# A change to a kernel

A Trainium2 kernel in raw Bass. Each change is traced through the code before it is run; then its result is given, and at the end why.

## The inputs

From the reference program:

~~~python
kernel_name = 'mk_gps_d1_gnn_r8_1d8c5e'
~~~

The reference program's inputs, by name, type and shape:

~~~text
x: float32 [2500, 1024]
src: int32 [42500]
dst: int32 [42500]
edge_weight: float32 [42500]
L0_gnn_W: float32 [1024, 1024]
L0_mix_Wq: float32 [1024, 1024]
L0_mix_bq: float32 [1024]
L0_mix_Wk: float32 [1024, 1024]
L0_mix_bk: float32 [1024]
L0_mix_Wv: float32 [1024, 1024]
L0_mix_bv: float32 [1024]
L0_mix_weights: float32 [16, 64, 64]
L0_ffn_w_gate: float32 [512, 1024]
L0_ffn_w_up: float32 [512, 1024]
L0_ffn_w_down: float32 [1024, 512]
~~~

## The kernel

This version passes the check below. Parts that the changes do not touch are left out, as marked.

~~~python
import numpy as np
import concourse.bass as bass
from concourse import mybir
F32 = mybir.dt.float32
F32R = mybir.dt.float32r
BF16 = mybir.dt.bfloat16
I32 = mybir.dt.int32
U32 = mybir.dt.uint32
ALU = mybir.AluOpType
ACT = mybir.ActivationFunctionType
AX = mybir.AxisListType
P = 128
NODES = 2500
EDGES = 42500
D = 1024
KT = D // P
INNER = 512
HEADS = 16
HD = D // HEADS
ROWS = 125
TILES = NODES // ROWS
GT = 4
GN = GT * ROWS
GROUPS = TILES // GT
LN_EPS = 1e-5
QUANT_EPS = 1e-5
ROUND = 1.5 * 2.0 ** 23
A_PITCH = 2560
CH_BLOCK = 8
PAIRS = CH_BLOCK // 2
FULL = EDGES // P
TAIL = EDGES - FULL * P
AHEAD = 2
PER_IT = 4
ITERS = 2 * GROUPS
BLOCKS = AHEAD + PER_IT * ITERS
CHUNKS = BLOCKS * CH_BLOCK
ROWS_C = CHUNKS + 2 * CH_BLOCK
assert CHUNKS * P >= EDGES
CT = ROWS_C // 4
SBUF_AT = 16640
SMALL_AT = SBUF_AT
KEYS_AT = SMALL_AT + 4096
W_AT = KEYS_AT + 5 * 4 * ROWS_C
S_AT = W_AT + 2 * 4 * KT * D
E_AT = S_AT + 4 * TILES * D
END_AT = 229368
def split_rows(eng, dst, src, sem):
    cut = 112
    eng.dma_start(dst[0:cut], src[0:cut]).then_inc(sem, 16)
    eng.dma_start(dst[cut:ROWS], src[cut:ROWS]).then_inc(sem, 16)
def layer_kernel(nc, x, src, dst, edge_weight, W, Wq, bq, Wk, bk, Wv, bv, mix_w, w_gate, w_up, w_down, out):
    A = nc.dram_tensor("A_dense", (A_PITCH, A_PITCH), F32).ap()
    key_d = nc.dram_tensor("key_rows", (ROWS_C, P), F32).ap()
    ew_d = nc.dram_tensor("weight_rows", (ROWS_C, P), F32).ap()
    xnT_d = nc.dram_tensor("xnT", (TILES, P, KT, ROWS), F32).ap()
    uT_d = nc.dram_tensor("uT", (2, P, KT, NODES), F32).ap()
    z_d = nc.dram_tensor("z", (NODES, D), F32).ap()
    r_d = nc.dram_tensor("r", (NODES, D), F32).ap()
    wT_d = nc.dram_tensor("ternary", (12, P, D), BF16).ap()
    cursor = {}
    def zone(label, at, end):
        cursor[label] = at
        def put(name, shape, dt=F32):
            size = 2 if dt == BF16 else 4
            here = cursor[label]
            cursor[label] = here + (int(np.prod(shape[1:])) * size + 31) // 32 * 32
            assert cursor[label] <= end, (name, cursor[label], end)
            return nc.alloc_sbuf_tensor_at(name, shape, dt, offset=here)
        return put
# ... lines 71 to 84 left out
    norms = small("norms", [P, 8, 2])
# ... lines 86 to 106 left out
    WH = wz("WH", [P, KT, D], F32R)
    WL = wz("WL", [P, KT, D], F32R)
    w1 = zone("W1", W_AT, S_AT)
    XT = w1("XT", [P, 2, KT, ROWS])
    iedge = w1("iedge", [P, 2, ROWS_C], I32)
    kT_sb = w1("kT_sb", [P, 8, P])
    X = zone("S1", S_AT, E_AT)("X", [P, TILES, D])
# ... lines 114 to 117 left out
    S = zone("S3", S_AT, E_AT)("S", [P, TILES, D])
    e1 = zone("E1", E_AT, END_AT)
    wst = e1("wst", [P, 2, D])
# ... lines 121 to 126 left out
    XN = zone("E1a", at, END_AT)("XN", [P, 2, D])
# ... lines 128 to 135 left out
    xt = e2("xt", [P, 2, KT, ROWS])
    xtH = [e2(f"xtH{i}", [P, KT, ROWS], F32R) for i in range(2)]
    xtL = [e2(f"xtL{i}", [P, KT, ROWS], F32R) for i in range(2)]
    bvb = e2("bvb", [P, D])
    at = cursor["E2"]
    e2a = zone("E2a", at, END_AT)
    uu = e2a("uu", [P, 2, 2, GN])
    e2b = zone("E2b", at, END_AT)
    fwb = e2b("fwb", [P, 2, D])
    fqb = e2b("fqb", [P, 2, D], BF16)
# ... lines 146 to 149 left out
    SH = w3("SH", [P, 2, D], F32R)
    SL = w3("SL", [P, 2, D], F32R)
# ... lines 152 to 156 left out
    AH = [e3(f"AH{i}", [P, GN], F32R) for i in range(2)]
    AL = [e3(f"AL{i}", [P, GN], F32R) for i in range(2)]
# ... lines 159 to 166 left out
    PS = nc.alloc_psum_tensor("PS", [P, 8, 512], F32)
    PS16 = PS[:, :, :].bitcast(BF16)
    def two_banks(slot):
        return PS[:, 2 * slot:2 * slot + 2, :].rearrange("p b n -> p (b n)")
    def by_block(ap):
        return ap.rearrange("p (k n) -> p k n", k=KT)
    def sem(name):
        return nc.alloc_semaphore(name)
    def sems(name, n=2):
        return [sem(f"{name}{i}") for i in range(n)]
    HALF = TILES // 2
    Q_BLOCKS = ITERS * KT // 2
    ZX_END = 32 * (HALF + 1)
# ... lines 180 to 184 left out
    s_tr0 = sem("s_tr0")
# ... lines 186 to 219 left out
    s_norm = sem("s_norm")
# ... lines 221 to 224 left out
    s_q = sems("s_q", 2)
# ... lines 226 to 233 left out
    s_rs = sem("s_rs")
# ... lines 235 to 237 left out
    s_s = sems("s_s", 2)
# ... lines 239 to 241 left out
    s_sq = sems("s_sq", 2)
# ... lines 243 to 249 left out
    s_ut = sems("s_ut", 2)
    s_vc = sem("s_vc")
    s_w2h = sem("s_w2h")
    s_w2l = sem("s_w2l")
# ... lines 254 to 256 left out
    s_wst = sems("s_wst", 2)
    s_wtr = sems("s_wtr", 2)
# ... lines 259 to 266 left out
    s_xth = sems("s_xth", 2)
    s_xtl = sems("s_xtl", 2)
# ... lines 269 to 272 left out
    def product3(o, lh, ll, rh, rl, start, stop):
        nc.tensor.matmul(o, lh, rl, start=start, stop=False)
        nc.tensor.matmul(o, ll, rh, start=False, stop=False)
        return nc.tensor.matmul(o, lh, rh, start=False, stop=stop)
    def edge_pair(dve, pair, uses, block_slot, i):
        slot = i % 2
        row, wrow = (b[:, block_slot, 2 * i * P:(2 * i + 2) * P] for b in (keyrow, ewrow))
        dve.wait_ge(s_pair[slot], uses)
        for c in range(2):
            col = bass.ds(pair * 2 + c, 1)
            nc.vector.scalar_tensor_tensor(junk[:, slot, 2 * c:2 * c + 2, :].rearrange("p a n -> p (a n)"), row,
                                           key[:, col], wrow, ALU.is_equal, ALU.mult, accum_out=wtot[:, col])
        nc.vector.scalar_tensor_tensor(junk[:, slot, 4, :], row[:, 0:P], key[:, bass.ds(pair * 2, 1)],
                                       earlier[:, 1, :], ALU.is_equal, ALU.mult,
                                       accum_out=dup[:, bass.ds(pair * 2, 1)])
        nc.vector.scalar_tensor_tensor(junk[:, slot, 5:7, :].rearrange("p a n -> p (a n)"), row,
                                       key[:, bass.ds(pair * 2 + 1, 1)],
                                       earlier[:, :, :].rearrange("p a n -> p (a n)"), ALU.is_equal, ALU.mult,
                                       accum_out=dup[:, bass.ds(pair * 2 + 1, 1)]).then_inc(s_pair[slot], 1)
    def edge_flags(dve, b):
        for k in range(2):
            dve.wait_ge(s_pair[k], (b + 1) * (PAIRS // 2))
        cols = bass.ds(b * CH_BLOCK, CH_BLOCK)
        nc.vector.tensor_scalar(dup[:, cols], dup[:, cols], 1.0, None, ALU.min).then_inc(s_flags, 1)
    def wait_stage4(eng):
        for i in range(2):
            eng.wait_ge(s_zx[i], 32 * (HALF + 1))
            eng.wait_ge(s_xt[i], 16 * (TILES + 1))
            eng.wait_ge(s_xth[i], TILES + 1 - i)
            eng.wait_ge(s_xtl[i], TILES + 1 - i)
            eng.wait_ge(s_mm[i], TILES)
            eng.wait_ge(s_xout[i], HALF * 16 + 32 * HALF)
            eng.wait_ge(s_fout[i], 16 * 6)
# ... lines 306 to 308 left out
    def _(sp):
# ... lines 310 to 330 left out
        sp.wait_ge(s_kout, 32)
        def load_key_rows(b, slot):
            for buf, dram in ((keyrow, key_d), (ewrow, ew_d)):
                sp.dma_start(buf[:, slot, :], dram[bass.ds(b * CH_BLOCK, CH_BLOCK), :].rearrange("(o c) p -> o (c p)", o=1)
                             .to_broadcast([P, CH_BLOCK * P])).then_inc(s_row[slot], 16)
        for b in range(AHEAD):
            load_key_rows(b, b)
        with sp.Fori(0, TILES // 2) as h:
            for i in range(2):
                sp.wait_ge(s_xev[i], h + 1)
                sp.dma_start(xnT_d[bass.ds(h * 2 + i, 1)].rearrange("o p k r -> (o p) (k r)"),
# ... lines 342 to 344 left out
        def load_group(g):
            sp.dma_start(xg[:, :, :, :].rearrange("p t k r -> p t (k r)"),
                         xnT_d[bass.ds(g * GT, GT)].rearrange("t p k r -> p t (k r)")).then_inc(s_xg, 16)
# ... lines 348 to 352 left out
            for k in range(2):
                sp.wait_ge(s_pair[k], (b + 1) * (PAIRS // 2))
            load_key_rows(b + AHEAD, b)
        def stage2_group(mat, w, g, first):
            it = g + mat * GROUPS
            if first:
                for j in range(2):
                    if mat or j:
                        pass
                    else:
                        sp.wait_ge(s_tr0, 1)
                    sp.dma_start(wst[:, j, :], w[j * P:(j + 1) * P, :]).then_inc(s_wst[j], 16)
            for j in range(KT):
                if first and j + 2 < KT:
                    sp.wait_ge(s_wtr[j % 2], mat * (KT // 2) + j // 2 + 1)
                    sp.dma_start(wst[:, j % 2, :], w[(j + 2) * P:(j + 3) * P, :]).then_inc(s_wst[j % 2], 16)
                if j:
                    out_u(mat, it, g, j - 1)
                elif not first:
                    out_u(mat, it - 1, g - 1, KT - 1)
                elif mat:
                    out_u(mat - 1, it - 1, GROUPS - 1, KT - 1)
                if j == 4:
                    for hl in (s_xgh, s_xgl):
                        sp.wait_ge(hl, it * GT + 2 * GT)
                    load_group((g + 2) % GROUPS)
                if j % 2:
                    b = it * PER_IT + AHEAD + j // 2
                    for k in range(2):
                        sp.wait_ge(s_pair[k], (b + 1) * (PAIRS // 2))
                    load_key_rows(b + AHEAD, (j // 2) % 2)
        def out_u(mat, it, g, j):
            sp.wait_ge(s_uev[j % 2], it * (KT // 2) + j // 2 + 1)
            sp.dma_start(uT_d[mat, :, j, bass.ds(g * GN, GN)], usb[:, j % 2, :]).then_inc(s_uout[j % 2], 16)
        def load_tile(t, i):
            sp.dma_start(xt[:, i].rearrange("p k r -> p (k r)"),
                         xnT_d[bass.ds(t, 1)].rearrange("o p k r -> (o p) (k r)")).then_inc(s_xt[i], 16)
        def load_units(g, j, jj, slot):
            for m in range(2):
                sp.dma_start(uu[:, slot, m, :], uT_d[m, :, bass.ds(j, 1), bass.ds(g * GN, GN)]
                             .rearrange("p o n -> p (o n)")).then_inc(s_ut[slot], 16)
        for mat, w in enumerate((Wq, Wk)):
            stage2_group(mat, w, 0, True)
            with sp.Fori(1, GROUPS) as g:
                stage2_group(mat, w, g, False)
        out_u(1, ITERS - 1, GROUPS - 1, KT - 1)
        for k in range(KT):
            if k >= 2:
                sp.wait_ge(s_w2h, k - 1)
                sp.wait_ge(s_w2l, k - 1)
            sp.dma_start(wst[:, k % 2, :], W[k * P:(k + 1) * P, :]).then_inc(s_wst[k % 2], 16)
            if k == 1:
                for i in range(2):
                    sp.wait_ge(s_uout[i], Q_BLOCKS * 16)
                    sp.wait_ge(s_u[i], Q_BLOCKS)
                    sp.wait_ge(s_sq[i], Q_BLOCKS)
                    sp.wait_ge(s_row[i], 32 * (BLOCKS // 2 + 1))
                    sp.wait_ge(s_pair[i], BLOCKS * PAIRS // 2)
                for i in range(2):
                    sp.wait_ge(s_Azero[i], 8 * A_PITCH // P)
                for i in range(2):
                    load_tile(i, i)
                for i in range(2):
                    load_units(0, i, i, i)
        with sp.Fori(0, TILES // 2) as h:
            for i in range(2):
                sp.wait_ge(s_xth[i], h + 1)
                sp.wait_ge(s_xtl[i], h + 1)
                load_tile((h * 2 + i + 2) % TILES, i)
                u = h * 2 + i + 1
                for jj in range(2):
                    sp.wait_ge(s_s[jj], u)
                    load_units((u // GT) % GROUPS, (u % GT) * 2 + jj, jj, jj)
        sp.wait_ge(s_w2h, KT)
        sp.wait_ge(s_w2l, KT)
        for j in range(KT):
            if j >= 2:
                sp.wait_ge(s_wtr[j % 2], KT + j // 2)
            sp.dma_start(wst[:, j % 2, :], Wv[j * P:(j + 1) * P, :]).then_inc(s_wst[j % 2], 16)
            if j == 1:
                sp.dma_start(bvb[:, :], bv.rearrange("(o n) -> o n", o=1).to_broadcast([P, D])).then_inc(s_bv, 16)
        for i in range(2):
            sp.wait_ge(s_wtr[i], KT + KT // 2)
            sp.wait_ge(s_ut[i], 32 * (TILES + 1))
            sp.wait_ge(s_s[i], TILES)
        def load_x(t, i):
            split_rows(sp, zx[:, i, :], x[bass.ds(t * ROWS, ROWS), :], s_zx[i])
        def load_rows(n):
            f, a = divmod(n % 12, 4)
            if f < 2:
                rows = (w_gate, w_up)[f][a * P:(a + 1) * P, :]
                sp.dma_start(fwb[:, n % 2, :], rows).then_inc(s_fw[n % 2], 16)
            else:
                rows = w_down[2 * a * P:2 * (a + 1) * P, :].rearrange("(b p) n -> p b n", p=P)
                sp.dma_start(fwb[:, n % 2, :].rearrange("p (b n) -> p b n", b=2), rows).then_inc(s_fw[n % 2], 16)
# ... lines 448 to 482 left out
        def load_A(s, g, i):
            sp.dma_start(Araw[:, i, :], A[bass.ds(s * ROWS, P), bass.ds(g * GN, GN)]).then_inc(s_Ar[i], 16)
# ... lines 485 to 497 left out
        def load_r(t, i):
            split_rows(sp, rt[:, i, :], r_d[bass.ds(t * ROWS, ROWS), :], s_zx[i])
# ... lines 500 to 511 left out
    def _(pool):
# ... lines 513 to 532 left out
        for i in range(A_PITCH // P):
            if i >= 2:
                pool.wait_ge(s_Azero[i % 2], 16 * (i // 2))
            pool.dma_start(A[i * P:(i + 1) * P, :].rearrange("p (r c) -> p r c", r=4),
                           zeros[:, None, :].to_broadcast([P, 4, A_PITCH // 4])).then_inc(s_Azero[i % 2], 16)
        for i in range(2):
            pool.wait_ge(s_Azero[i], 8 * A_PITCH // P)
# ... lines 540 to 562 left out
        def load_z(g):
            split_rows(pool, zr[:, :, :], z_d[bass.ds(g * GN, GN), :].rearrange("(t r) d -> r t d", r=ROWS), s_zin)
        def store_r(g):
            split_rows(pool, r_d[bass.ds(g * GN, GN), :].rearrange("(t r) d -> r t d", r=ROWS), zr[:, :, :], s_rout)
# ... lines 567 to 582 left out
    def _(act):
# ... lines 584 to 600 left out
        def high_of_group_tile(n_group, t):
            nc.scalar.activation(xgH[:, bass.ds(n_group % 2, 1), :, t * ROWS:(t + 1) * ROWS]
                                 .rearrange("p o k r -> p (o k) r"), xg[:, t], ACT.Copy).then_inc(s_xgh, 1)
# ... lines 604 to 608 left out
        def high_of_rows(mat, j):
            act.wait_ge(s_wtr[j % 2], mat * (KT // 2) + j // 2 + 1)
            nc.scalar.activation(WH[:, :, j * P:(j + 1) * P], by_block(two_banks(j % 2)), ACT.Copy).then_inc(s_wh[j % 2], 1)
        def evacuate_u(it, j):
            m = it * (KT // 2) + j // 2
            act.wait_ge(s_u[j % 2], m + 1)
            act.wait_ge(s_uout[j % 2], m * 16)
            nc.scalar.activation(usb[:, j % 2, :], PS[:, 6 + j % 2, 0:GN], ACT.Copy).then_inc(s_uev[j % 2], 1)
        def stage2_group(mat, g, first):
            it = g + mat * GROUPS
            if first:
                for i in range(2):
                    if mat:
                        act.wait_ge(s_q[i], mat * GROUPS * KT // 2)
                for j in range(2):
                    high_of_rows(mat, j)
            for j in range(KT):
                m = it * (KT // 2) + j // 2
                act.wait_ge(s_q[j % 2], m + 1)
                act.wait_ge(s_u[j % 2], m)
                bias = bqk[:, mat, j:j + 1]
                nc.scalar.activation(qH[:, j % 2, :], PS[:, 4 + j % 2, 0:GN], ACT.Identity, bias=bias)
                nc.scalar.activation(squares[:, j % 2, :], PS[:, 4 + j % 2, 0:GN], ACT.Square, bias=bias,
                                     accum_out=ssq[:, bass.ds(it * KT + j, 1)]).then_inc(s_sq[j % 2], 1)
                if first and j + 2 < KT:
                    high_of_rows(mat, j + 2)
                if j:
                    evacuate_u(it, j - 1)
                elif mat or not first:
                    evacuate_u(it - 1, KT - 1)
                if j == 0:
                    act.wait_ge(s_xg, it * 16 + 32)
                if j < GT:
                    high_of_group_tile(it + 1, j)
        for mat in range(2):
            stage2_group(mat, 0, True)
            with act.Fori(1, GROUPS) as g:
                stage2_group(mat, g, False)
        evacuate_u(ITERS - 1, KT - 1)
        def high_of_tile(i, m):
            act.wait_ge(s_xt[i], m * 16 + 16)
            act.wait_ge(s_mm[i], m)
            nc.scalar.activation(xtH[i][:, :, :], xt[:, i], ACT.Copy).then_inc(s_xth[i], 1)
        act.wait_ge(s_norm, 2)
        nc.scalar.activation(norms[:, 1, :], PS[:, 7, 0:2], ACT.Sqrt).then_inc(s_norm, 1)
        act.wait_ge(s_norm, 6)
        nc.scalar.activation(norms[:, 4, :], norms[:, 3, :], ACT.Exp, scale=-0.5).then_inc(s_norm, 1)
        for k in range(KT):
            act.wait_ge(s_wst[k % 2], 16 * (KT + k // 2 + 1))
            nc.scalar.activation(WH[:, k, :], wst[:, k % 2, :], ACT.Copy).then_inc(s_w2h, 1)
            if k == 0:
                high_of_tile(0, 0)
        act.wait_ge(s_norm, 4)
        act.wait_ge(s_xg, 16 * (ITERS + 2))
        with act.Fori(0, HALF) as h:
            for i in range(2):
                high_of_tile(1 - i, h + i)
                for jj in range(2):
                    act.wait_ge(s_ut[jj], (h * 2 + i) * 32 + 32)
                    for m in range(2):
                        nc.scalar.activation(uu[:, jj, m, :], uu[:, jj, m, :], ACT.Exp,
                                             scale=norms[:, 2, m:m + 1]).then_inc(s_exp[jj], 1)
                act.wait_ge(s_mm[i], h + 1)
                nc.scalar.activation(S[0:ROWS, bass.ds(h * 2 + i, 1), :].rearrange("p o n -> p (o n)"),
                                     two_banks(i)[0:ROWS], ACT.Copy).then_inc(s_supev[i], 1)
        for j in range(KT):
            act.wait_ge(s_wtr[j % 2], KT + j // 2 + 1)
            nc.scalar.activation(WH[:, :, j * P:(j + 1) * P], by_block(two_banks(2 + j % 2)), ACT.Copy).then_inc(s_wh[j % 2], 1)
        with act.Fori(0, 3) as h:
# ... lines 678 to 694 left out
        def high_of_sources(s, i, m):
            act.wait_ge(s_Ar[i], m * 16 + 16)
            act.wait_ge(s_pe5[i], m)
            nc.scalar.activation(AH[i][0:ROWS, :], Araw[0:ROWS, i, :], ACT.Copy)
            nc.scalar.activation(SH[0:ROWS, i, :], S[0:ROWS, bass.ds(s, 1), :].rearrange("p o n -> p (o n)"),
                                 ACT.Copy).then_inc(s_hi5[i], 1)
        def high_of_pair(g, h):
            for i in range(2):
                high_of_sources(h * 2 + i, i, g * HALF + h)
        def deviation(g):
            act.wait_ge(s_rmv, g + 1)
            nc.scalar.activation(std[0:ROWS, 0:GT], group_mv[0:ROWS, :, 1], ACT.Sqrt, bias=eps[0:ROWS, :]).then_inc(s_std, 1)
        def integers(g, d):
            act.wait_ge(s_rq[d % 2], g * (GT // 2) + d // 2 + 1)
            nc.scalar.activation(rq16[0:ROWS, bass.ds(g * GT + d, 1), :].rearrange("p o n -> p (o n)"),
                                 rc[0:ROWS, d % 2, :], ACT.Identity, bias=neg_round[0:ROWS, :]).then_inc(s_rq16[d % 2], 1)
# ... lines 711 to 724 left out
        def transposed_x(i, m):
            act.wait_ge(s_rtr[i], m + 1)
            act.wait_ge(s_q[i], Q_BLOCKS + m)
            nc.scalar.activation(rqT[:, i, :, 0:ROWS], by_block(PS16[:, 6, :])[:, :, 0:ROWS], ACT.Copy).then_inc(s_rqT[i], 1)
        def silu_gate(t, i, m):
            act.wait_ge(s_q[i], Q_BLOCKS + m + 1)
            act.wait_ge(s_h[i], m)
            nc.scalar.activation(gate[0:ROWS, i, :], PS[0:ROWS, 2 * i, :], ACT.Silu,
                                 scale=g_back[0:ROWS, bass.ds(t, 1)]).then_inc(s_gate[i], 1)
# ... lines 734 to 751 left out
    def _(dve):
# ... lines 753 to 794 left out
        def low_of_group_tile(n_group, t, n):
            dve.wait_ge(s_xgh, n)
            cols = (bass.ds(n_group % 2, 1), slice(None), slice(t * ROWS, (t + 1) * ROWS))
            nc.vector.tensor_tensor(xgL[(slice(None),) + cols].rearrange("p o k r -> p (o k) r"), xg[:, t],
                                    xgH[(slice(None),) + cols].rearrange("p o k r -> p (o k) r").bitcast(F32),
                                    ALU.subtract).then_inc(s_xgl, 1)
        for t in range(GT):
            low_of_group_tile(0, t, t + 1)
        def low_of_rows(mat, j):
            dve.wait_ge(s_wh[j % 2], mat * (KT // 2) + j // 2 + 1)
            cols = slice(j * P, (j + 1) * P)
            nc.vector.tensor_tensor(WL[:, :, cols], by_block(two_banks(j % 2)), WH[:, :, cols].bitcast(F32),
                                    ALU.subtract).then_inc(s_wl[j % 2], 1)
        def stage2_group(mat, g, first):
            it = g + mat * GROUPS
            if first:
                for j in range(2):
                    low_of_rows(mat, j)
            for j in range(KT):
                m = it * (KT // 2) + j // 2
                dve.wait_ge(s_sq[j % 2], m + 1)
                nc.vector.scalar_tensor_tensor(qL[:, j % 2, :], PS[:, 4 + j % 2, 0:GN], bqk[:, mat, j:j + 1],
                                               qH[:, j % 2, :].bitcast(F32), ALU.add,
                                               ALU.subtract).then_inc(s_ql[j % 2], 1)
                if first and j + 2 < KT:
                    low_of_rows(mat, j + 2)
                if j < GT:
                    low_of_group_tile(it + 1, j, it * GT + GT + j + 1)
                b = it * PER_IT + AHEAD + j // 2
                if j % 2 == 0:
                    dve.wait_ge(s_row[(j // 2) % 2], (it * (PER_IT // 2) + AHEAD // 2 + j // 4 + 1) * 32)
                for i in range(2):
                    edge_pair(dve, b * PAIRS + (j % 2) * 2 + i, b * (PAIRS // 2) + j % 2, (j // 2) % 2, (j % 2) * 2 + i)
                if j % 2:
                    edge_flags(dve, b)
        for mat in range(2):
            stage2_group(mat, 0, True)
            with dve.Fori(1, GROUPS) as g:
                stage2_group(mat, g, False)
        for i in range(2):
            dve.wait_ge(s_sq[i], ITERS * KT // 2)
        nc.vector.tensor_reduce(norms[:, 0, :], ssq[:, :].rearrange("p (m n) -> p m n", m=2), AX.X, ALU.add).then_inc(s_norm, 1)
        dve.wait_ge(s_norm, 3)
        nc.vector.reciprocal(norms[:, 2, :], norms[:, 1, :]).then_inc(s_norm, 1)
        dve.wait_ge(s_norm, 4)
        nc.vector.tensor_tensor(norms[:, 3, :], PS[:, 7, 0:2], norms[:, 2, :], ALU.mult).then_inc(s_norm, 1)
        dve.wait_ge(s_norm, 5)
        nc.vector.tensor_tensor(norms[:, 3, :], norms[:, 3, :], norms[:, 2, :], ALU.mult).then_inc(s_norm, 1)
        dve.wait_ge(s_norm, 7)
        nc.vector.tensor_scalar(norms[:, 5, :], norms[:, 4, :], HD ** -0.5, None, ALU.mult).then_inc(s_norm, 1)
        dve.wait_ge(s_norm, 8)
        nc.vector.tensor_tensor(norms[:, 6, 0:1], norms[:, 5, 0:1], norms[:, 5, 1:2], ALU.mult).then_inc(s_norm, 1)
        def low_of_tile(i, m):
            dve.wait_ge(s_xth[i], m + 1)
            nc.vector.tensor_tensor(xtL[i][:, :, :], xt[:, i], xtH[i][:, :, :].bitcast(F32), ALU.subtract).then_inc(s_xtl[i], 1)
        for k in range(KT):
            dve.wait_ge(s_w2h, k + 1)
            nc.vector.tensor_tensor(WL[:, k, :], wst[:, k % 2, :], WH[:, k, :].bitcast(F32), ALU.subtract).then_inc(s_w2l, 1)
            if k == 0:
                low_of_tile(0, 0)
        dve.wait_ge(s_norm, 9)
        with dve.Fori(0, HALF) as h:
            for i in range(2):
                u = h * 2 + i
                low_of_tile(1 - i, h + i)
                for jj in range(2):
                    dve.wait_ge(s_exp[jj], u * 2 + 2)
                    nc.vector.scalar_tensor_tensor(uu[:, jj, 0, :], uu[:, jj, 0, :], norms[:, 6, 0:1], uu[:, jj, 1, :],
                                                   ALU.mult, ALU.mult).then_inc(s_phi[jj], 1)
                for jj in range(2):
                    dve.wait_ge(s_s[jj], u + 1)
                    nc.vector.tensor_copy(s_all[0:ROWS, bass.ds((u // GT) * GT, GT), bass.ds(((u % GT) * 2 + jj) * 2, 2)],
                                          PS[0:ROWS, 4 + jj, 0:2 * GT].rearrange("p (d n) -> p d n", n=2)).then_inc(s_scp[jj], 1)
        for jj in range(2):
            dve.wait_ge(s_scp[jj], TILES)
        for jj in range(2):
            dve.wait_ge(s_s[jj], TILES)
        nc.vector.reciprocal(rs_all[0:ROWS], s_all[0:ROWS]).then_inc(s_rs, 1)
        for j in range(KT):
            dve.wait_ge(s_wh[j % 2], KT + j // 2 + 1)
            cols = slice(j * P, (j + 1) * P)
            nc.vector.tensor_tensor(WL[:, :, cols], by_block(two_banks(2 + j % 2)), WH[:, :, cols].bitcast(F32),
                                    ALU.subtract).then_inc(s_wl[j % 2], 1)
            if j == 1:
                dve.wait_ge(s_rs, 1)
# ... lines 880 to 919 left out
        def low_of_sources(s, i, m):
            dve.wait_ge(s_hi5[i], m + 1)
            nc.vector.tensor_tensor(AL[i][0:ROWS, :], Araw[0:ROWS, i, :], AH[i][0:ROWS, :].bitcast(F32), ALU.subtract)
            nc.vector.tensor_tensor(SL[0:ROWS, i, :], S[0:ROWS, bass.ds(s, 1), :].rearrange("p o n -> p (o n)"),
                                    SH[0:ROWS, i, :].bitcast(F32), ALU.subtract).then_inc(s_lo5[i], 1)
        def low_of_pair(g, h):
            for i in range(2):
                low_of_sources(h * 2 + i, i, g * HALF + h)
        def add_z(g):
            dve.wait_ge(s_zin, g * 32 + 32)
            for d in range(GT):
                if d < GT - 1:
                    dve.wait_ge(s_acc[d], g + 1)
                else:
                    dve.wait_ge(s_pe5[1], g * HALF + HALF)
                nc.vector.tensor_tensor(zr[0:ROWS, d, :], two_banks(d)[0:ROWS], zr[0:ROWS, d, :], ALU.add).then_inc(s_r[d], 1)
        def row_stats(g):
            for d in range(GT):
                dve.wait_ge(s_r[d], g + 1)
                for c in range(2):
                    nc.vector.bn_stats(stats[0:ROWS, d, c, :], zr[0:ROWS, d, c * 512:(c + 1) * 512]).then_inc(s_rst, 1)
            dve.wait_ge(s_rst, g * 8 + 8)
            dve.sem_inc(s_go2, 1)
            for d in range(GT):
                last = nc.vector.bn_aggr(group_mv[0:ROWS, d, :], stats[0:ROWS, d, :, :].rearrange("p c n -> p (c n)"))
            last.then_inc(s_rmv, 1)
        def inverse_deviation(g):
            dve.wait_ge(s_std, g + GROUPS + 1)
            nc.vector.reciprocal(rstd[0:ROWS, 0:GT], std[0:ROWS, 0:GT]).then_inc(s_rstd, 1)
            dve.wait_ge(s_rstd, g + GROUPS + 1)
# ... lines 950 to 1015 left out
    def _(pe):
        def transposes(slot, rows):
            for k in range(KT):
                last = nc.tensor.transpose(by_block(two_banks(slot))[:, k, :], rows[:, k * P:(k + 1) * P], ident[:, :])
            return last
# ... lines 1021 to 1038 left out
        def transpose_rows(mat, j):
            m = mat * (KT // 2) + j // 2
            pe.wait_ge(s_wst[j % 2], m * 16 + 16)
            pe.wait_ge(s_wh[j % 2], m)
            pe.wait_ge(s_wl[j % 2], m)
            transposes(j % 2, wst[:, j % 2, :]).then_inc(s_wtr[j % 2], 1)
        def maps(it, j):
            m = it * (KT // 2) + j // 2
            pe.wait_ge(s_ql[j % 2], m + 1)
            pe.wait_ge(s_uev[j % 2], m)
            product3(PS[:, 6 + j % 2, 0:GN], bdH[:, j, :], bdL[:, j, :], qH[:, j % 2, :], qL[:, j % 2, :],
                     True, True).then_inc(s_u[j % 2], 1)
        def stage2_group(mat, g, first):
            it = g + mat * GROUPS
            if first:
                for j in range(2):
                    transpose_rows(mat, j)
            pe.wait_ge(s_xgl, it * GT + GT)
            for j in range(KT):
                m = it * (KT // 2) + j // 2
                if first:
                    pe.wait_ge(s_wl[j % 2], mat * (KT // 2) + j // 2 + 1)
                pe.wait_ge(s_sq[j % 2], m)
                pe.wait_ge(s_ql[j % 2], m)
                cols = slice(j * P, (j + 1) * P)
                for k in range(KT):
                    rh, rl = (b[:, bass.ds(it % 2, 1), k, :].rearrange("p o n -> p (o n)") for b in (xgH, xgL))
                    last = product3(PS[:, 4 + j % 2, 0:GN], WH[:, k, cols], WL[:, k, cols], rh, rl,
                                    k == 0, k == KT - 1)
                last.then_inc(s_q[j % 2], 1)
                if first and j + 2 < KT:
                    transpose_rows(mat, j + 2)
                if j:
                    maps(it, j - 1)
                elif mat or not first:
                    maps(it - 1, KT - 1)
        for mat in range(2):
            stage2_group(mat, 0, True)
            with pe.Fori(1, GROUPS) as g:
                stage2_group(mat, g, False)
        maps(ITERS - 1, KT - 1)
        pe.wait_ge(s_norm, 1)
        pe.wait_ge(s_uev[1], Q_BLOCKS)
        nc.tensor.matmul(PS[:, 7, 0:2], earlier[:, 0, :], norms[:, 0, :], start=True, stop=True).then_inc(s_norm, 1)
        def tile_products(i, ready=None, half_ready=None):
            order = [(k, c) for k in range(KT) for c in range(2)]
            if half_ready:
                order = [(k, c) for c in range(2) for k in range(KT)]
            for k, c in order:
                if ready is not None and c == 0:
                    pe.wait_ge(ready, k + 1)
                if half_ready and k == 0:
                    half_ready(c)
                cols = slice(c * 512, (c + 1) * 512)
                last = product3(PS[0:ROWS, 2 * i + c, :], xtH[i][:, k, :], xtL[i][:, k, :], WH[:, k, cols],
                                WL[:, k, cols], k == 0, k == KT - 1)
            last.then_inc(s_mm[i], 1)
        pe.wait_ge(s_pad, 5)
        def map_sums(u):
            for jj in range(2):
                pe.wait_ge(s_phi[jj], u + 1)
                pe.wait_ge(s_scp[jj], u)
                for d in range(GT):
                    last = nc.tensor.matmul(PS[0:ROWS, 4 + jj, 2 * d:2 * d + 2], uu[:, jj, 0, d * ROWS:(d + 1) * ROWS],
                                            sel[:, :], start=True, stop=True)
                last.then_inc(s_s[jj], 1)
        for i in range(2):
            pe.wait_ge(s_xtl[i], 1)
            tile_products(i, ready=s_w2l if i == 0 else None)
            map_sums(i)
        with pe.Fori(1, HALF) as h:
            for i in range(2):
                pe.wait_ge(s_xtl[i], h + 1)
                pe.wait_ge(s_supev[i], h)
                tile_products(i)
                map_sums(h * 2 + i)
        def transpose_rows_v(j):
            pe.wait_ge(s_wst[j % 2], (KT + KT // 2 + j // 2) * 16 + 16)
            pe.wait_ge(s_wl[j % 2], KT + j // 2)
            transposes(2 + j % 2, wst[:, j % 2, :]).then_inc(s_wtr[j % 2], 1)
        def rows_of_half(c):
            for j in range(4 * c + 2 if c else 0, 4 * c + 6 if not c else KT):
                transpose_rows_v(j)
            for k in range(2):
                pe.wait_ge(s_wl[k], KT + 2 * c + 2)
        for jj in range(2):
# ... lines 1125 to 1179 left out
        def transpose_x(t, i, m):
            if i == 0:
                pe.wait_ge(s_rqT[1], m)
            else:
                pe.wait_ge(s_rqT[0], m + 1)
            for k in range(KT):
                last = nc.tensor.transpose(PS16[:, 6, k * P:k * P + ROWS],
                                           rq16[0:ROWS, bass.ds(t, 1), k * P:(k + 1) * P].rearrange("p o n -> p (o n)"),
                                           ident16[0:ROWS, 0:ROWS])
            last.then_inc(s_rtr[i], 1)
        def down_blocks(c, k):
            return wT[:, 2, 2 * c:2 * c + 2, :].rearrange("p a (b n) -> p (a b) n", b=2)[:, :, k * P:(k + 1) * P]
        def gate_up(i, m):
            pe.wait_ge(s_rqT[i], m + 1)
            pe.wait_ge(s_h[i], m)
            for c in range(2):
                for k in range(KT):
                    last = nc.tensor.matmul(PS[0:ROWS, 2 * i + c, :], rqT[:, i, k, 0:ROWS], wT[:, c, :, k * P:(k + 1) * P],
                                            start=k == 0, stop=k == KT - 1)
            last.then_inc(s_q[i], 1)
# ... lines 1200 to 1228 left out
_INS = ['x', 'src', 'dst', 'edge_weight', 'L0_gnn_W', 'L0_mix_Wq', 'L0_mix_bq', 'L0_mix_Wk', 'L0_mix_bk',
        'L0_mix_Wv', 'L0_mix_bv', 'L0_mix_weights', 'L0_ffn_w_gate', 'L0_ffn_w_up', 'L0_ffn_w_down']
def kernel(**inputs):
# ... lines 1232 to 1235 left out
    for name in _INS:
        a = np.ascontiguousarray(inputs[name])
        arrays["in_" + name] = a
        args.append(nc.dram_tensor("in_" + name, a.shape, mybir.dt.from_np(a.dtype), kind="ExternalInput").ap())
    args.append(nc.dram_tensor("out_r", (NODES, D), F32, kind="ExternalOutput").ap())
# ... lines 1241 to 1244 left out
~~~

## The check

Each version is built for the chip and then run in the instruction-level simulator with its race detector on. The run must end, and the outputs must be finite and agree with the reference within bounds. A version can fail by a data race, a semaphore race, a deadlock, NaN or inf, wrong values, a read of memory that it has not written, or a refusal by the build. The simulator fills memory that was never written with NaN and refuses most reads of bytes that still belong to an earlier tile. The race detector takes semaphore waits and drains, with what follows from them, as order. Queue order serves between TensorE's matmuls and transposes, except in the row-tile case below; on another engine it does not order a compute instruction's write after an earlier compute instruction's read, whatever the distance. It also counts as data races, when nothing orders them, two engines on one PSUM bank and 32-partition quadrant, reads included; two matmuls from different row tiles of one tiling mode into one bank and quadrant; and two Pool instructions in which different Q7 cores both read or both write the same 16 partitions, the cores being counted from each operand's start partition. A wait on an engine's compute instruction covers its earlier compute instructions. Most reads of SBUF or PSUM bytes last written under another tensor's name are refused, padding included.

## Change 1, to the kernel above

~~~diff
--- before.py
+++ after.py
@@ -139,7 +139,7 @@
     bvb = e2("bvb", [P, D])
     at = cursor["E2"]
     e2a = zone("E2a", at, END_AT)
-    uu = e2a("uu", [P, 2, 2, GN])
+    uu = e2a("uu", [P, 2, 2, 2, GN])
     e2b = zone("E2b", at, END_AT)
     fwb = e2b("fwb", [P, 2, D])
     fqb = e2b("fqb", [P, 2, D], BF16)
@@ -335,6 +335,11 @@
                              .to_broadcast([P, CH_BLOCK * P])).then_inc(s_row[slot], 16)
         for b in range(AHEAD):
             load_key_rows(b, b)
+        def load_row_block(w, j):
+            sp.dma_start(wst[:, j % 2, :], w[j * P:(j + 1) * P, :]).then_inc(s_wst[j % 2], 16)
+        sp.wait_ge(s_tr0, 1)
+        for j in range(2):
+            load_row_block(Wq, j)
         with sp.Fori(0, TILES // 2) as h:
             for i in range(2):
                 sp.wait_ge(s_xev[i], h + 1)
@@ -353,25 +358,19 @@
             for k in range(2):
                 sp.wait_ge(s_pair[k], (b + 1) * (PAIRS // 2))
             load_key_rows(b + AHEAD, b)
-        def stage2_group(mat, w, g, first):
+        def stage2_group(mat, g, rows=None):
             it = g + mat * GROUPS
-            if first:
-                for j in range(2):
-                    if mat or j:
-                        pass
-                    else:
-                        sp.wait_ge(s_tr0, 1)
-                    sp.dma_start(wst[:, j, :], w[j * P:(j + 1) * P, :]).then_inc(s_wst[j], 16)
             for j in range(KT):
-                if first and j + 2 < KT:
-                    sp.wait_ge(s_wtr[j % 2], mat * (KT // 2) + j // 2 + 1)
-                    sp.dma_start(wst[:, j % 2, :], w[(j + 2) * P:(j + 3) * P, :]).then_inc(s_wst[j % 2], 16)
+                if rows is not None:
+                    sp.wait_ge(s_wtr[j % 2], rows * (KT // 2) + j // 2 + 1)
+                    load_row_block((Wq, Wk, W)[rows + (j + 2) // KT], (j + 2) % KT)
                 if j:
                     out_u(mat, it, g, j - 1)
-                elif not first:
+                elif isinstance(g, int) and g == 0:
+                    if mat:
+                        out_u(mat - 1, it - 1, GROUPS - 1, KT - 1)
+                else:
                     out_u(mat, it - 1, g - 1, KT - 1)
-                elif mat:
-                    out_u(mat - 1, it - 1, GROUPS - 1, KT - 1)
                 if j == 4:
                     for hl in (s_xgh, s_xgl):
                         sp.wait_ge(hl, it * GT + 2 * GT)
@@ -387,20 +386,23 @@
         def load_tile(t, i):
             sp.dma_start(xt[:, i].rearrange("p k r -> p (k r)"),
                          xnT_d[bass.ds(t, 1)].rearrange("o p k r -> (o p) (k r)")).then_inc(s_xt[i], 16)
-        def load_units(g, j, jj, slot):
+        def load_units(u, slot):
             for m in range(2):
-                sp.dma_start(uu[:, slot, m, :], uT_d[m, :, bass.ds(j, 1), bass.ds(g * GN, GN)]
-                             .rearrange("p o n -> p (o n)")).then_inc(s_ut[slot], 16)
-        for mat, w in enumerate((Wq, Wk)):
-            stage2_group(mat, w, 0, True)
-            with sp.Fori(1, GROUPS) as g:
-                stage2_group(mat, w, g, False)
+                sp.dma_start(uu[:, slot, :, m, :], uT_d[m, :, bass.ds((u % GT) * 2, 2), bass.ds((u // GT) % GROUPS * GN, GN)]
+                             ).then_inc(s_ut[slot], 16)
+        stage2_group(0, 0, rows=0)
+        with sp.Fori(1, GROUPS - 1) as g:
+            stage2_group(0, g)
+        stage2_group(0, GROUPS - 1, rows=1)
+        stage2_group(1, 0)
+        with sp.Fori(1, GROUPS) as g:
+            stage2_group(1, g)
         out_u(1, ITERS - 1, GROUPS - 1, KT - 1)
         for k in range(KT):
             if k >= 2:
                 sp.wait_ge(s_w2h, k - 1)
                 sp.wait_ge(s_w2l, k - 1)
-            sp.dma_start(wst[:, k % 2, :], W[k * P:(k + 1) * P, :]).then_inc(s_wst[k % 2], 16)
+                load_row_block(W, k)
             if k == 1:
                 for i in range(2):
                     sp.wait_ge(s_uout[i], Q_BLOCKS * 16)
@@ -413,16 +415,15 @@
                 for i in range(2):
                     load_tile(i, i)
                 for i in range(2):
-                    load_units(0, i, i, i)
+                    load_units(i, i)
         with sp.Fori(0, TILES // 2) as h:
             for i in range(2):
                 sp.wait_ge(s_xth[i], h + 1)
                 sp.wait_ge(s_xtl[i], h + 1)
                 load_tile((h * 2 + i + 2) % TILES, i)
-                u = h * 2 + i + 1
                 for jj in range(2):
-                    sp.wait_ge(s_s[jj], u)
-                    load_units((u // GT) % GROUPS, (u % GT) * 2 + jj, jj, jj)
+                    sp.wait_ge(s_s[jj], h * 2 + i + 1)
+                load_units(h * 2 + i + 2, i)
         sp.wait_ge(s_w2h, KT)
         sp.wait_ge(s_w2l, KT)
         for j in range(KT):
@@ -433,7 +434,7 @@
                 sp.dma_start(bvb[:, :], bv.rearrange("(o n) -> o n", o=1).to_broadcast([P, D])).then_inc(s_bv, 16)
         for i in range(2):
             sp.wait_ge(s_wtr[i], KT + KT // 2)
-            sp.wait_ge(s_ut[i], 32 * (TILES + 1))
+            sp.wait_ge(s_ut[i], 32 * (HALF + 1))
             sp.wait_ge(s_s[i], TILES)
         def load_x(t, i):
             split_rows(sp, zx[:, i, :], x[bass.ds(t * ROWS, ROWS), :], s_zx[i])
@@ -533,6 +534,8 @@
         for i in range(A_PITCH // P):
             if i >= 2:
                 pool.wait_ge(s_Azero[i % 2], 16 * (i // 2))
+            if i >= 4:
+                pool.wait_ge(s_sq[i % 2], (i - 4) // 2 + 1)
             pool.dma_start(A[i * P:(i + 1) * P, :].rearrange("p (r c) -> p r c", r=4),
                            zeros[:, None, :].to_broadcast([P, 4, A_PITCH // 4])).then_inc(s_Azero[i % 2], 16)
         for i in range(2):
@@ -614,12 +617,9 @@
             act.wait_ge(s_u[j % 2], m + 1)
             act.wait_ge(s_uout[j % 2], m * 16)
             nc.scalar.activation(usb[:, j % 2, :], PS[:, 6 + j % 2, 0:GN], ACT.Copy).then_inc(s_uev[j % 2], 1)
-        def stage2_group(mat, g, first):
+        def stage2_group(mat, g, own=False, ahead=False):
             it = g + mat * GROUPS
-            if first:
-                for i in range(2):
-                    if mat:
-                        act.wait_ge(s_q[i], mat * GROUPS * KT // 2)
+            if own:
                 for j in range(2):
                     high_of_rows(mat, j)
             for j in range(KT):
@@ -630,43 +630,49 @@
                 nc.scalar.activation(qH[:, j % 2, :], PS[:, 4 + j % 2, 0:GN], ACT.Identity, bias=bias)
                 nc.scalar.activation(squares[:, j % 2, :], PS[:, 4 + j % 2, 0:GN], ACT.Square, bias=bias,
                                      accum_out=ssq[:, bass.ds(it * KT + j, 1)]).then_inc(s_sq[j % 2], 1)
-                if first and j + 2 < KT:
+                if own and j + 2 < KT:
                     high_of_rows(mat, j + 2)
+                if ahead:
+                    high_of_rows(mat + 1, j)
                 if j:
                     evacuate_u(it, j - 1)
-                elif mat or not first:
+                elif not own:
                     evacuate_u(it - 1, KT - 1)
                 if j == 0:
                     act.wait_ge(s_xg, it * 16 + 32)
                 if j < GT:
                     high_of_group_tile(it + 1, j)
-        for mat in range(2):
-            stage2_group(mat, 0, True)
-            with act.Fori(1, GROUPS) as g:
-                stage2_group(mat, g, False)
+        stage2_group(0, 0, own=True)
+        with act.Fori(1, GROUPS - 1) as g:
+            stage2_group(0, g)
+        stage2_group(0, GROUPS - 1, ahead=True)
+        stage2_group(1, 0)
+        with act.Fori(1, GROUPS) as g:
+            stage2_group(1, g)
         evacuate_u(ITERS - 1, KT - 1)
         def high_of_tile(i, m):
             act.wait_ge(s_xt[i], m * 16 + 16)
             act.wait_ge(s_mm[i], m)
             nc.scalar.activation(xtH[i][:, :, :], xt[:, i], ACT.Copy).then_inc(s_xth[i], 1)
-        act.wait_ge(s_norm, 2)
-        nc.scalar.activation(norms[:, 1, :], PS[:, 7, 0:2], ACT.Sqrt).then_inc(s_norm, 1)
-        act.wait_ge(s_norm, 6)
-        nc.scalar.activation(norms[:, 4, :], norms[:, 3, :], ACT.Exp, scale=-0.5).then_inc(s_norm, 1)
         for k in range(KT):
             act.wait_ge(s_wst[k % 2], 16 * (KT + k // 2 + 1))
             nc.scalar.activation(WH[:, k, :], wst[:, k % 2, :], ACT.Copy).then_inc(s_w2h, 1)
             if k == 0:
                 high_of_tile(0, 0)
+        act.wait_ge(s_norm, 2)
+        nc.scalar.activation(norms[:, 1, :], PS[:, 7, 0:2], ACT.Sqrt).then_inc(s_norm, 1)
+        act.wait_ge(s_norm, 6)
+        nc.scalar.activation(norms[:, 4, :], norms[:, 3, :], ACT.Exp, scale=-0.5).then_inc(s_norm, 1)
         act.wait_ge(s_norm, 4)
         act.wait_ge(s_xg, 16 * (ITERS + 2))
         with act.Fori(0, HALF) as h:
             for i in range(2):
                 high_of_tile(1 - i, h + i)
                 for jj in range(2):
-                    act.wait_ge(s_ut[jj], (h * 2 + i) * 32 + 32)
+                    if jj == 0:
+                        act.wait_ge(s_ut[i], h * 32 + 32)
                     for m in range(2):
-                        nc.scalar.activation(uu[:, jj, m, :], uu[:, jj, m, :], ACT.Exp,
+                        nc.scalar.activation(uu[:, i, jj, m, :], uu[:, i, jj, m, :], ACT.Exp,
                                              scale=norms[:, 2, m:m + 1]).then_inc(s_exp[jj], 1)
                 act.wait_ge(s_mm[i], h + 1)
                 nc.scalar.activation(S[0:ROWS, bass.ds(h * 2 + i, 1), :].rearrange("p o n -> p (o n)"),
@@ -805,9 +811,9 @@
             cols = slice(j * P, (j + 1) * P)
             nc.vector.tensor_tensor(WL[:, :, cols], by_block(two_banks(j % 2)), WH[:, :, cols].bitcast(F32),
                                     ALU.subtract).then_inc(s_wl[j % 2], 1)
-        def stage2_group(mat, g, first):
+        def stage2_group(mat, g, own=False, ahead=False):
             it = g + mat * GROUPS
-            if first:
+            if own:
                 for j in range(2):
                     low_of_rows(mat, j)
             for j in range(KT):
@@ -816,8 +822,10 @@
                 nc.vector.scalar_tensor_tensor(qL[:, j % 2, :], PS[:, 4 + j % 2, 0:GN], bqk[:, mat, j:j + 1],
                                                qH[:, j % 2, :].bitcast(F32), ALU.add,
                                                ALU.subtract).then_inc(s_ql[j % 2], 1)
-                if first and j + 2 < KT:
+                if own and j + 2 < KT:
                     low_of_rows(mat, j + 2)
+                if ahead:
+                    low_of_rows(mat + 1, j)
                 if j < GT:
                     low_of_group_tile(it + 1, j, it * GT + GT + j + 1)
                 b = it * PER_IT + AHEAD + j // 2
@@ -827,13 +835,24 @@
                     edge_pair(dve, b * PAIRS + (j % 2) * 2 + i, b * (PAIRS // 2) + j % 2, (j // 2) % 2, (j % 2) * 2 + i)
                 if j % 2:
                     edge_flags(dve, b)
-        for mat in range(2):
-            stage2_group(mat, 0, True)
-            with dve.Fori(1, GROUPS) as g:
-                stage2_group(mat, g, False)
+        stage2_group(0, 0, own=True)
+        with dve.Fori(1, GROUPS - 1) as g:
+            stage2_group(0, g)
+        stage2_group(0, GROUPS - 1, ahead=True)
+        stage2_group(1, 0)
+        with dve.Fori(1, GROUPS) as g:
+            stage2_group(1, g)
         for i in range(2):
             dve.wait_ge(s_sq[i], ITERS * KT // 2)
         nc.vector.tensor_reduce(norms[:, 0, :], ssq[:, :].rearrange("p (m n) -> p m n", m=2), AX.X, ALU.add).then_inc(s_norm, 1)
+        def low_of_tile(i, m):
+            dve.wait_ge(s_xth[i], m + 1)
+            nc.vector.tensor_tensor(xtL[i][:, :, :], xt[:, i], xtH[i][:, :, :].bitcast(F32), ALU.subtract).then_inc(s_xtl[i], 1)
+        for k in range(KT):
+            dve.wait_ge(s_w2h, k + 1)
+            nc.vector.tensor_tensor(WL[:, k, :], wst[:, k % 2, :], WH[:, k, :].bitcast(F32), ALU.subtract).then_inc(s_w2l, 1)
+            if k == 0:
+                low_of_tile(0, 0)
         dve.wait_ge(s_norm, 3)
         nc.vector.reciprocal(norms[:, 2, :], norms[:, 1, :]).then_inc(s_norm, 1)
         dve.wait_ge(s_norm, 4)
@@ -844,14 +863,6 @@
         nc.vector.tensor_scalar(norms[:, 5, :], norms[:, 4, :], HD ** -0.5, None, ALU.mult).then_inc(s_norm, 1)
         dve.wait_ge(s_norm, 8)
         nc.vector.tensor_tensor(norms[:, 6, 0:1], norms[:, 5, 0:1], norms[:, 5, 1:2], ALU.mult).then_inc(s_norm, 1)
-        def low_of_tile(i, m):
-            dve.wait_ge(s_xth[i], m + 1)
-            nc.vector.tensor_tensor(xtL[i][:, :, :], xt[:, i], xtH[i][:, :, :].bitcast(F32), ALU.subtract).then_inc(s_xtl[i], 1)
-        for k in range(KT):
-            dve.wait_ge(s_w2h, k + 1)
-            nc.vector.tensor_tensor(WL[:, k, :], wst[:, k % 2, :], WH[:, k, :].bitcast(F32), ALU.subtract).then_inc(s_w2l, 1)
-            if k == 0:
-                low_of_tile(0, 0)
         dve.wait_ge(s_norm, 9)
         with dve.Fori(0, HALF) as h:
             for i in range(2):
@@ -859,7 +870,7 @@
                 low_of_tile(1 - i, h + i)
                 for jj in range(2):
                     dve.wait_ge(s_exp[jj], u * 2 + 2)
-                    nc.vector.scalar_tensor_tensor(uu[:, jj, 0, :], uu[:, jj, 0, :], norms[:, 6, 0:1], uu[:, jj, 1, :],
+                    nc.vector.scalar_tensor_tensor(uu[:, i, jj, 0, :], uu[:, i, jj, 0, :], norms[:, 6, 0:1], uu[:, i, jj, 1, :],
                                                    ALU.mult, ALU.mult).then_inc(s_phi[jj], 1)
                 for jj in range(2):
                     dve.wait_ge(s_s[jj], u + 1)
@@ -869,6 +880,7 @@
             dve.wait_ge(s_scp[jj], TILES)
         for jj in range(2):
             dve.wait_ge(s_s[jj], TILES)
+            dve.wait_ge(s_ut[jj], 32 * (HALF + 1))
         nc.vector.reciprocal(rs_all[0:ROWS], s_all[0:ROWS]).then_inc(s_rs, 1)
         for j in range(KT):
             dve.wait_ge(s_wh[j % 2], KT + j // 2 + 1)
@@ -1048,15 +1060,15 @@
             pe.wait_ge(s_uev[j % 2], m)
             product3(PS[:, 6 + j % 2, 0:GN], bdH[:, j, :], bdL[:, j, :], qH[:, j % 2, :], qL[:, j % 2, :],
                      True, True).then_inc(s_u[j % 2], 1)
-        def stage2_group(mat, g, first):
+        def stage2_group(mat, g, own=False, ahead=False):
             it = g + mat * GROUPS
-            if first:
+            if own:
                 for j in range(2):
                     transpose_rows(mat, j)
             pe.wait_ge(s_xgl, it * GT + GT)
             for j in range(KT):
                 m = it * (KT // 2) + j // 2
-                if first:
+                if own or mat and isinstance(g, int) and g == 0:
                     pe.wait_ge(s_wl[j % 2], mat * (KT // 2) + j // 2 + 1)
                 pe.wait_ge(s_sq[j % 2], m)
                 pe.wait_ge(s_ql[j % 2], m)
@@ -1066,16 +1078,21 @@
                     last = product3(PS[:, 4 + j % 2, 0:GN], WH[:, k, cols], WL[:, k, cols], rh, rl,
                                     k == 0, k == KT - 1)
                 last.then_inc(s_q[j % 2], 1)
-                if first and j + 2 < KT:
+                if own and j + 2 < KT:
                     transpose_rows(mat, j + 2)
+                if ahead:
+                    transpose_rows(mat + 1, j)
                 if j:
                     maps(it, j - 1)
-                elif mat or not first:
+                elif not own:
                     maps(it - 1, KT - 1)
-        for mat in range(2):
-            stage2_group(mat, 0, True)
-            with pe.Fori(1, GROUPS) as g:
-                stage2_group(mat, g, False)
+        stage2_group(0, 0, own=True)
+        with pe.Fori(1, GROUPS - 1) as g:
+            stage2_group(0, g)
+        stage2_group(0, GROUPS - 1, ahead=True)
+        stage2_group(1, 0)
+        with pe.Fori(1, GROUPS) as g:
+            stage2_group(1, g)
         maps(ITERS - 1, KT - 1)
         pe.wait_ge(s_norm, 1)
         pe.wait_ge(s_uev[1], Q_BLOCKS)
@@ -1094,24 +1111,24 @@
                                 WL[:, k, cols], k == 0, k == KT - 1)
             last.then_inc(s_mm[i], 1)
         pe.wait_ge(s_pad, 5)
-        def map_sums(u):
+        def map_sums(i, u):
             for jj in range(2):
                 pe.wait_ge(s_phi[jj], u + 1)
                 pe.wait_ge(s_scp[jj], u)
                 for d in range(GT):
-                    last = nc.tensor.matmul(PS[0:ROWS, 4 + jj, 2 * d:2 * d + 2], uu[:, jj, 0, d * ROWS:(d + 1) * ROWS],
+                    last = nc.tensor.matmul(PS[0:ROWS, 4 + jj, 2 * d:2 * d + 2], uu[:, i, jj, 0, d * ROWS:(d + 1) * ROWS],
                                             sel[:, :], start=True, stop=True)
                 last.then_inc(s_s[jj], 1)
         for i in range(2):
             pe.wait_ge(s_xtl[i], 1)
             tile_products(i, ready=s_w2l if i == 0 else None)
-            map_sums(i)
+            map_sums(i, i)
         with pe.Fori(1, HALF) as h:
             for i in range(2):
                 pe.wait_ge(s_xtl[i], h + 1)
                 pe.wait_ge(s_supev[i], h)
                 tile_products(i)
-                map_sums(h * 2 + i)
+                map_sums(i, h * 2 + i)
         def transpose_rows_v(j):
             pe.wait_ge(s_wst[j % 2], (KT + KT // 2 + j // 2) * 16 + 16)
             pe.wait_ge(s_wl[j % 2], KT + j // 2)
~~~

### Trace

1. The diff in order.
- `uu` goes from `[P,2,2,GN]` to `[P,2,2,2,GN]`, 8000 to 16000 bytes.
- sp: `load_row_block` is added. Wq rows 0 and 1 are loaded into `wst` before the xnT store loop, after `s_tr0`.
- sp `stage2_group`: `rows=0` streams Wq 2..7 and Wk 0,1. `rows=1` (mat 0, g=4) streams Wk 2..7 and W 0,1.
- `load_units(u, slot)`: one slot per unit, holding both jj.
- W loop: only k>=2 is loaded. The final `s_ut` count becomes 32*(HALF+1).
- Pool: the A-zeroing DMAs are paced by `s_sq`.
- ACT, DVE, PE: Wk transposes and splits move into group 4 of mat 0 (`ahead`), on banks 0-3, `s_wtr`, `s_wh`, `s_wl`. ACT's `s_q` wait at the start of mat 1 is removed.
- ACT and DVE: the W splits go ahead of the norm chain.
- The `uu` operands gain index i. DVE gets an `s_ut` wait before `rs_all`.

2. Does `uu` fit? BLOCKS=42, ROWS_C=352, W_AT=27776, S_AT=93312, E_AT=175232, so E has 54136 bytes. Printed E2 items are xt 8000, xtH 8000, xtL 8000, bvb 4096, together 28096. With uu that is 44096, and with wst (8192, live beside them) 52288. This leaves 1848 bytes; lines 128-135 are left out. The total cannot be formed, so a small risk of refusal stays.

3. Does the new `load_units` copy match in shape? The destination `uu[:, slot, :, m, :]` is [128,2,500] and the source `uT_d[m, :, ds((u%4)*2,2), ds(...)]` is [128,2,500]. The partition is dim 0 on the SBUF side. u=0 takes j 0,1; u=5 takes j 2,3 of group 1; u=19 takes j 6,7 of group 4. u=20 and 21 wrap to group 0 with j 0,1 and 2,3, in bounds. The reads of `uT_d` follow `s_uout[i] >= 640`, and 40 stores per parity give 640.

4. The slots of `uu`. Unit u uses slot i=u%2. ACT waits `s_ut[i] >= h*32+32`: h=0 takes the first two DMAs, h=9 needs 320. sp refills slot i for u+2 only after `s_s[0]` and `s_s[1]` reach u+1, so PE has read both jj. PE waited on `s_phi`, and DVE on `s_exp`. The last count is 32+10*32=352=32*(HALF+1). No two refills of a slot overlap, so `s_ut` has no ambiguous wait. Exp in place, then the DVE product, use the same indices as `map_sums`.

5. Who else touches the enlarged bytes? `fwb` and its neighbours share them. sp waits `s_ut` 352 and `s_s` 20 before going on. DVE has the same waits before it writes `rs_all`, which covers the two unused refills. For earlier E1 tenants, sp at k==1 waits on `s_uout`, `s_u`, `s_sq`, `s_row`, `s_pair` and `s_Azero`: these cover usb, the q buffers, key rows, junk and zeros.

6. The `wst` stream. Group 0, j=6: `s_wtr[0] >= 4`, Wq row 6 transposed at PE's j=4; Wk 0 goes in. j=7: `s_wtr[1] >= 4`; Wk 1. Group 4, j=0: `s_wtr[0] >= 5`, Wk row 0 transposed; Wk 2 goes in. j=6: `s_wtr[0] >= 8`; W 0 goes in as the ninth increment on slot 0. ACT then waits 16*(8+0+1)=144, matching. k=2 waits `s_w2h`, `s_w2l` >= 1, so W 0 is consumed. V's thresholds still start at 13*16.

7. Is Wk written over Wq while PE reads it? PE at group 4 step j issues the q matmuls with columns j, then `transpose_rows(1, j)`. ACT writes WH columns j after `s_wtr` for that transpose; matmuls complete in program order, so the reads are over. DVE writes WL after `s_wh`. q step j+1 reads other columns. In (1,0) PE waits `s_wl[j%2] >= 4+j//2+1`, true data. The removed `s_q` waits are replaced by this per-column order.

8. Banks 0-3 in `ahead`: ACT reads after `s_wtr`, DVE after `s_wh`, and PE rewrites the slot after `s_wl >= m`. For j=2, m=5, met by low_of_rows(1,0). q stays in banks 4,5 and u in 6,7.

9. Can group 4 block? sp at step j waits for PE's transpose j. That needs `wst` from sp step j-2, `s_wh` and `s_wl` from ACT and DVE step j-2, and q j. q j needs `s_sq` and `s_ql` of j-2. ACT step j waits on transpose j, which PE issues before maps(j-1); ACT's evacuate_u(j-1) follows. DVE's key rows for step j were loaded about three sp steps earlier. At j=4 sp wants the xgh and xgl counts of step 3. Every edge goes back to an earlier step, so there is no cycle.

10. Pool pacing: i=4 waits `s_sq[0] >= 1`, i=19 waits `s_sq[1] >= 8`, while 40 arrive per parity. The printed stage 2 waits on no zeroing count; sp asks for it only at k==1. This closes.

11. Norm chain after the W splits. DVE's reduce gives `s_norm` 1 first. PE then does its matmul (2) and goes to tile_products. ACT's eight copies need `s_wst`, and sp needs `s_w2h` and `s_w2l`, produced by loops that no longer wait on the norms. `high_of_tile(0,0)` needs sp's load at k==1, after waits that stage 2 meets. ACT overwrites WH after `evacuate_u(ITERS-1, ...)`, which waits `s_u[1] >= 40`, behind the last q. No cycle.

12. The early Wq load. Previously `s_wst` also carried sp's xnT loop waits. WH aliases XT, whose stores may still run. ACT's group-0 high tiles must consume xg, loaded by sp after that loop, and DVE's `low_of_group_tile(0, ...)` needs them. The exact ACT wait is in left-out lines.

13. The same early load reaches PE. `transpose_rows(0, 0)` writes banks 0-1 after `s_wst`, `s_wh >= 0` and `s_wl >= 0`, ahead of `pe.wait_ge(s_xgl, ...)`. The old chain held `s_xev[i] >= 10`; the new one does not. If stage 1 transposed x into slots 0 and 1 with no closing `s_xev` wait, the last evacuation would race with it. The slots and waits are in left-out PE lines 1021-1038, so this stays open. The position of `s_tr0`'s increment is left out too; if it came after the x transposes, sp would block.

14. Forecast. All printed counts, slots and column hazards close. The riskiest new accesses are the overwriting of WH and WL in group 4, closed by `act.wait_ge(s_wtr[j % 2], ...)`, and the early Wq transposes, which only unprinted lines can settle. Ranked doubts: a PSUM race at the end of stage 1, then space, then `s_tr0`. A pass is expected, with a data race as the main alternative.

Verdict before the run: it passes the check (chance of passing: 66 in 100).

### Result

The version passed the check.

## Why change 1 passed

A near version failed with a data race:

~~~text
RaceCondition: Single-core race (core 0)
WRITE(rs_all_112) without proper synchronization with prior op WRITE(uu_109) that updates s_ut1 to 336, but this WRITE only waited on s_ut1 >= 320. The prior op is SDMA packets on HWDGE queue of SP (qSPDynamicHW) engines 0,1,2,3,4,5,6,7,8,9,10,11,12,13,14,15 (#310 on engine 0).
Prior Instruction I-745 :  SP DMACopy out=[dt.float32@uu_109_set+2000:[[4000, 128], [1000, 2], [1, 500]], R64[SP_bcreg0_lo:SP_bcreg0_hi]] in=[dt.float32@uT_set:R[SP_tmp_743][[20000, 128], [2500, 2], [1, 500]], R64[SP_bcreg0_lo:SP_bcreg0_hi]] queue=qSPDynamicHW mode=Copy oob_is_err=True cce_op=AluOpType.bypass single_packet=False ant_dge_precooked=True  update:S[s_ut1]+=16
[cut]
~~~

From that version to this one:

~~~diff
--- before.py
+++ after.py
@@ -881,4 +881,5 @@
         for jj in range(2):
             dve.wait_ge(s_s[jj], TILES)
+            dve.wait_ge(s_ut[jj], 32 * (HALF + 1))
         nc.vector.reciprocal(rs_all[0:ROWS], s_all[0:ROWS]).then_inc(s_rs, 1)
         for j in range(KT):
~~~

The easiest place to break is the end of the `uu` prefetch. The last trip of sp's loop (h=9) calls `load_units` for units 20 and 21, which no engine consumes. Each call issues two DMAs of 16, so `s_ut[i]` ends at 32 + 10*32 = 352. ACT's last wait is 9*32+32 = 320, and everything after it, up to `s_s` at 20, inherits only that. The refill of unit 21 goes into slot 1 of `uu`, and per the message its bytes overlap `rs_all`.

In the near version DVE reached the `rs_all` reciprocal with only `s_s` and what it implies. The message reports the DMA that brings `s_ut1` to 336 against a write that "only waited on s_ut1 >= 320". The added `dve.wait_ge(s_ut[jj], 32 * (HALF + 1))` asks for 352, the full count of both DMAs of the refill. The rule comes from the message and the check. The Trainium skill's DMA page agrees: only a DMA's full semaphore count means that its data has landed.

The kernel before the change also had an unused last refill and no such DVE wait. There `uu` was 8000 bytes, so `rs_all` was likely outside the refilled bytes; its placement is not printed.

On a chip. No chip run of this version is shown, and a pass in the simulator leaves that open.

The trace in hindsight. Step 5 decided it: DVE's waits before `rs_all` "covers the two unused refills", with step 4's counts 320 and 352, both confirmed by the message and the code.

Step 9 is false in "Every edge goes back to an earlier step": sp at step j waits for transpose j, and ACT at step j waits for it too, both in the same step. These are acyclic because transpose j itself needs only `wst`, `s_wh` and `s_wl` of step j-2 and q j, and q j needs `s_sq` and `s_ql` of j-2.

The pass settles, for the check, the space doubt of step 2 and the doubts of steps 12 and 13 on the early Wq load and `s_tr0`. Those three rested on left-out lines.

To carry over. When a prefetch buffer grows and its loop still issues refills that nobody consumes, check that the next writer of any overlapping bytes waits for the semaphore's final count, or for a signal that follows another engine's wait for it, not only for the last count a consumer needed.
